# A change to a kernel

A Trainium2 kernel in Tile. Each change is traced through the code before it is run; then its result is given, and at the end why.

## The inputs

From the reference program:

~~~python
kernel_name = 'mk_seq_preln_d1_jaxref_r4_86b858'
def setup_inputs(seed: int=0):
    np.random.seed(seed)
    _w = jnp.asarray
    def _L0_attn_setup():
        import math
        import jax, jax.numpy as jnp
        import numpy as np
        N_EMBD = 256
        N_HEAD = 16
        HEAD_DIM = N_EMBD // N_HEAD
        def alibi_slopes(n_heads):
            start = 2.0 ** (-2.0 ** (-(math.log2(n_heads) - 3)))
            return np.array([start * start ** i for i in range(n_heads)], dtype=np.float32)
        key = jax.random.key(seed)
        k1, k2, k3 = jax.random.split(key, 3)
        B, T, C = (2, 512, N_EMBD)
        x = jax.random.normal(k1, (B, T, C), dtype=jnp.float32)
        w_attn = jax.random.normal(k2, (3 * C, C), dtype=jnp.float32) * (1.0 / math.sqrt(C))
        w_proj = jax.random.normal(k3, (C, C), dtype=jnp.float32) * (1.0 / math.sqrt(C))
        return {'x': x, 'w_attn': w_attn, 'w_proj': w_proj}
    _L0_attn_in = _L0_attn_setup()
    def _L0_ffn_setup():
        import jax, jax.numpy as jnp
        import numpy as np
        H = 16
        E = 8
        EPS = 1e-05
        def _layernorm(x, g, b):
            mu = jnp.mean(x, axis=-1, keepdims=True)
            var = jnp.mean(jnp.square(x - mu), axis=-1, keepdims=True)
            return (x - mu) * jax.lax.rsqrt(var + EPS) * g + b
        key = jax.random.key(seed)
        T, B, C = (256, 8, 256)
        ks = jax.random.split(key, 12)
        s = 0.02
        return {'x': jax.random.normal(ks[0], (T, B, C), jnp.float32), 'in_proj_w': jax.random.normal(ks[1], (3 * C, C), jnp.float32) * s, 'in_proj_b': jnp.zeros((3 * C,), jnp.float32), 'out_w': jax.random.normal(ks[2], (C, C), jnp.float32) * s, 'out_b': jnp.zeros((C,), jnp.float32), 'ln1_g': jnp.ones((C,), jnp.float32), 'ln1_b': jnp.zeros((C,), jnp.float32), 'router_w': jax.random.normal(ks[3], (E, C), jnp.float32) * s, 'router_b': jnp.zeros((E,), jnp.float32), 'w1': jax.random.normal(ks[4], (E, C, C), jnp.float32) * s, 'b1': jnp.zeros((E, C), jnp.float32), 'w2': jax.random.normal(ks[5], (E, C, C), jnp.float32) * s, 'b2': jnp.zeros((E, C), jnp.float32), 'ln2_g': jnp.ones((C,), jnp.float32), 'ln2_b': jnp.zeros((C,), jnp.float32)}
    _L0_ffn_in = _L0_ffn_setup()
    _d = {'L0_attn_x': _L0_attn_in['x'], 'L0_attn_w_attn': _L0_attn_in['w_attn'], 'L0_attn_w_proj': _L0_attn_in['w_proj'], 'L0_ffn_in_proj_w': _L0_ffn_in['in_proj_w'], 'L0_ffn_in_proj_b': _L0_ffn_in['in_proj_b'], 'L0_ffn_out_w': _L0_ffn_in['out_w'], 'L0_ffn_out_b': _L0_ffn_in['out_b'], 'L0_ffn_ln1_g': _L0_ffn_in['ln1_g'], 'L0_ffn_ln1_b': _L0_ffn_in['ln1_b'], 'L0_ffn_router_w': _L0_ffn_in['router_w'], 'L0_ffn_router_b': _L0_ffn_in['router_b'], 'L0_ffn_w1': _L0_ffn_in['w1'], 'L0_ffn_b1': _L0_ffn_in['b1'], 'L0_ffn_w2': _L0_ffn_in['w2'], 'L0_ffn_b2': _L0_ffn_in['b2'], 'L0_ffn_ln2_g': _L0_ffn_in['ln2_g'], 'L0_ffn_ln2_b': _L0_ffn_in['ln2_b']}
    _x0 = _d['L0_attn_x']
    _d['L0_attn_x'] = jax.random.normal(jax.random.fold_in(jax.random.key(seed), 1), (4, 1024, 256), dtype=_x0.dtype)
    del _x0
    return _d
~~~

## The kernel

This version passes the check below. Parts that the changes do not touch are left out, as marked.

~~~python
import math
from contextlib import ExitStack
import concourse.bass as bass
import concourse.tile as tile
from concourse import mybir
from concourse._compat import with_exitstack
F32 = mybir.dt.float32
BF16 = mybir.dt.bfloat16
I32 = mybir.dt.int32
AF = mybir.ActivationFunctionType
ALU = mybir.AluOpType
AX = mybir.AxisListType
PSUM = bass.MemoryType.PSUM
P = 128
B, T, C = 4, 1024, 256
H, D, E = 16, 16, 8
S = 32
G = H // 4
NT = T // P
CC = C // P
QC = 512
EPS = 1e-5
W = 256
PC = W // P
NC = T // W
# ... lines 26 to 28 left out
N_COLUMNS = NT * B
# ... lines 30 to 45 left out
KQ_BUFS = 2
# ... lines 47 to 49 left out
SUMS_BY, INVERTED_BY, Y_BY, DIVIDED_BY, PROJECTED_BY = 7.0, 14.0, 18.0, 29.0, 31.0
EXP_ZERO = -126 * math.log(2.0)
IDENT, MASK_Q, MASK_K, K_ROWS, SLOPES, Q_ROW, IOTA, EARLIER = (
    0, P, 2 * P, 3 * P, 3 * P + T, 3 * P + T + G, 3 * P + T + G + 1, 3 * P + T + G + 1 + E,
# ... lines 54 to 58 left out
def general_layer(ctx: ExitStack, tc: tile.TileContext, x, wq, wk, wv, wp, w_in, w_out, w_r,
# ... lines 60 to 65 left out
    xs = [keep.tile([P, NT, C], F32, tag=f"x{b}", name=f"x{b}") for b in range(B)]
    x_in = lambda b: x[b].rearrange("(n p) c -> p n c", p=P)
    half = NT // 2
# ... lines 69 to 77 left out
    wq_sb = load("wq", wq, [P, CC, G * P], nc.scalar, pad)
    wk_sb = load("wk", wk, [P, CC, G * P], nc.scalar, pad)
# ... lines 80 to 82 left out
    wp_sb = load("wp", wp, [P, CC, C], into=pad)
# ... lines 84 to 99 left out
    def row(at, n=C):
        return row_sb[:, at:at + n]
    def normalised(dst, src, n, name):
        stats = small.tile([P, NT, 6], F32, tag="stats", name=f"stats_{name}")
        mv = small.tile([P, NT, 2], F32, tag="mv", name=f"mv_{name}")
        rstd = small.tile([P, NT], F32, tag="rstd", name=f"rstd_{name}")
# ... lines 106 to 122 left out
    with first as part:
# ... lines 124 to 130 left out
        for n in range(2):
            v = pad.tile([P, NT, H, S], F32, tag=f"v{n}", name=f"v{n}")
            nc.gpsimd.memset(v, 0.0)
            nc.gpsimd.memset(v[:, :, :, D:D + 1], 1.0)
            values.append(v)
            m = pad.tile([P, NT, P], F32, tag=f"low{n}", name=f"low{n}")
            nc.gpsimd.memset(m, 0.0)
            lowest.append(m)
        turned, ready = {}, {}
        def prepare(b):
# ... lines 141 to 153 left out
            for i in range(NT):
# ... lines 155 to 166 left out
        def largest(b, g):
# ... lines 168 to 191 left out
            part_low = small.tile([P, 2, NT, 4], F32, tag="part_low", name=f"low_{name}")
            nc.gpsimd.memset(part_low[:, 1, :half], 3e38)
            for i in range(NT):
# ... lines 195 to 230 left out
        def attend(b, g, ys):
# ... lines 232 to 234 left out
            for c in range(T // QC):
# ... lines 236 to 245 left out
                for kb in range(n_k):
                    own = kb >= half * c
                    off = (kb - half * c) * P if own else 0
                    for pair in range(2):
# ... lines 250 to 262 left out
                        waiting.append((kb, off, pair, pt))
# ... lines 264 to 268 left out
                yt = act.tile([P, QC], F32, tag="yt", name=f"yt_{name}")
                nc.scalar.copy(yt, pv)
                pm = ps_m.tile([P, 4, 4, S], F32, tag="m", name=f"yp_{name}")
                for i in range(4):
                    nc.tensor.transpose(
                        pm[:, i].rearrange("p j s -> p (j s)"), yt[:, i * P:(i + 1) * P], ident
# ... lines 275 to 286 left out
        def project(b, ys):
            for c in range(T // QC):
                yc = act.tile([P, CC, QC], F32, tag="yc", name=f"yc_{b}_{c}", bufs=1)
                flipped(yc, ys[c], ps_m, "m", f"ycp_{b}_{c}", nc.vector.tensor_copy)
                for i in range(half):
                    pm = ps_m.tile([P, QC], F32, tag="m", name=f"op_{b}_{c}")
                    for cc in range(CC):
                        nc.tensor.matmul(
                            pm[:, :C], yc[:, cc, i * P:(i + 1) * P], wp_sb[:, cc],
                            start=cc == 0, stop=cc == CC - 1,
                        )
                    at = xs[b][:, c * half + i]
                    nc.vector.tensor_tensor(at, at, pm[:, :C], ALU.add)
# ... lines 300 to 309 left out
        for b in range(B):
# ... lines 311 to 314 left out
            for g in range(G):
                nxt = ahead(b + (g + 1) // G, (g + 1) % G)
# ... lines 317 to 319 left out
            project(b, ys)
    with ExitStack() as part:
        wts = part.enter_context(pool("wts", 1))
        act = part.enter_context(pool("fact", 2))
# ... lines 324 to 335 left out
        state = [dict() for _ in range(NT)]
        def front(i):
# ... lines 338 to 417 left out
            before = act.tile([P, B, E, E], F32, tag="before", name=f"before_{i}", bufs=1)
# ... lines 419 to 447 left out
        def experts(i):
# ... lines 449 to 451 left out
            for e in range(E):
# ... lines 453 to 468 left out
                st["he"].append(he)
# ... lines 470 to 494 left out
        for _ in front(0):
            pass
        for i in range(NT):
            nxt = front(i + 1) if i + 1 < NT else iter(())
# ... lines 499 to 522 left out
def fast_layer(ctx: ExitStack, tc: tile.TileContext, odd, x, wq, wk, wv, wp, w_in, w_out, w_r,
               w1, b1, w2, b2, rows, consts, pick, out):
    halves = {}
    def span(ap):
        row = ap.ap[0][0]
        lo = ap.offset % row if row else ap.offset
        return ap.tensor.name, lo, lo + sum((n - 1) * step for step, n in list(ap.ap)[1:])
    def told(ins, operands):
        spans = [span(ap) for ap in operands]
        mine = [(seen, lo // QC) for name, lo, _ in spans for seen in [halves.get(name)] if seen]
        spans = [s for s in spans if s[0] not in halves]
        for seen, half in mine:
            for other, theirs in seen[1 - half]:
                if other.engine != ins.ins.engine and not any(
                    a == b and lo <= up and down <= hi
                    for a, lo, hi in spans for b, down, up in theirs
                ):
                    tc.declare_no_dep(ins.ins, other, reason="another bank of the pair")
            seen[half].append((ins.ins, spans))
    nc = Core(tc.nc, told)
    pool = lambda name, bufs, **k: tc.tile_pool(name=name, bufs=bufs, **k)
    keep = ctx.enter_context(pool("keep", 1))
    small = ctx.enter_context(pool("small", 4))
    dram = ctx.enter_context(pool("dram", 1, space=bass.MemoryType.DRAM))
    xpool = ctx.enter_context(pool("xpool", X_BUFS))
    fact = ctx.enter_context(pool("fact", 1))
    ends = ctx.enter_context(pool("ends", 1))
    ctx.enter_context(tc.manual_schedule())
    attention = ExitStack()
    pad = attention.enter_context(pool("pad", 1))
    act = attention.enter_context(pool("act", 1))
    probs = attention.enter_context(pool("probs", N_PROBS))
    ps_s = attention.enter_context(pool("ps_s", 1, space=PSUM))
    def const(name, shape, dtype=F32, into=keep):
        return into.tile(shape, dtype, tag=name, name=name)
    def load(name, src, shape, engine=nc.sync, into=keep):
        t = const(name, shape, into=into)
        engine.dma_start(t, src)
        return t
    half_of, n_pairs, taken = [], [0], []
    tail_banks = []
    def pair_of_banks(name):
        half_of.clear()
        n_pairs[0] += 1
        taken.append(n_pairs[0] % 4)
        return ps_s.tile([P, 2, QC], F32, tag=f"s{n_pairs[0] % 4}", name=name)
    def bank(name):
        if tail_banks:
            return tail_banks[0].tile([P, QC], F32, tag="m", name=name)
        if half_of:
            return half_of.pop()
        pair = pair_of_banks(name)
        halves[pair.tensor.name] = [], []
        half_of.append(pair[:, 1])
        return pair[:, 0]
    batches = [(c, b) for c in range(NC) for b in range(B)]
# ... lines 579 to 584 stand in the diff
        t = xpool.tile([P, PC, C], F32, tag="x", name=f"x_{c}_{b}")
        nc.sync.dma_start(
            t, x[b].rearrange("(n p) c -> p n c", p=P)[:, PC * c:PC * (c + 1)]
        )
        xs[c, b] = t
    low_con = load("low_con", consts[:, SLOPES:], [P, N_CONST - SLOPES], nc.scalar)
    con = lambda at, n=1: low_con[:, at - SLOPES:at - SLOPES + n]
    load_x(0)
    ident = load("ident", consts[:, IDENT:IDENT + P], [P, P], nc.scalar)
    slotted = fact.tile([P, 2, CC, G * P], F32, tag="qkv", name="slotted")
    nc.sync.dma_start(slotted[:, 0], wq)
    nc.scalar.dma_start(slotted[:, 1], wk)
    wv_sb = load("wv", wv, [P, CC, C], into=pad)
    load_x(1)
    load_x(2)
    q_by = const("q_by", [P, G])
    nc.vector.memset(q_by, 0.0)
    for j in range(4):
        r = j * S + D
        nc.scalar.dma_start(q_by[r + 1:r + 2], consts[r:r + 1, SLOPES:SLOPES + G])
    mask = fact.tile([P, P], F32, tag="sc", name="mask")
    nc.scalar.dma_start(mask, consts[:, MASK_Q:MASK_Q + P])
    wp_sb = load("wp", wp, [P, CC, C], into=ends)
    w_in_sb = const("w_in", [P, CC, 3 * C + E])
    nc.sync.dma_start(w_in_sb[:, :, :3 * C], w_in)
    w_out_sb = const("w_out", [P, CC, C + E])
    nc.sync.dma_start(w_out_sb[:, :, :C], w_out)
    w_r_sb = load("w_r", w_r, [P, CC, E])
    columns = const("columns", [P, 4, CC])
    for k, at in enumerate((G1, B1, B_OUT, B_IN + 2 * C)):
        nc.sync.dma_start(columns[:, k], rows[at:at + C].rearrange("(c p) -> p c", p=P))
    row_sb = load("rows", rows[G1:].partition_broadcast(P), [P, N_ROWS - G1])
    def row(at, n=C):
        return row_sb[:, at - G1:at - G1 + n]
    def wide(a):
        return a.unsqueeze(1).to_broadcast([P, B] + list(a.shape)[1:])
    minus_half = const("minus_half", [P, 1])
    nc.vector.memset(minus_half, -0.5)
    at_row = con(Q_ROW)
    number_i = const("number_i", [P, 1], I32)
    nc.gpsimd.iota(number_i, pattern=[[0, 1]], base=0, channel_multiplier=1)
    pos = fact.tile([P, T], F32, tag="pr", name="pos", bufs=2)
    nc.gpsimd.iota(
        pos, pattern=[[1, T]], base=-T // 2, channel_multiplier=0,
        allow_small_or_imprecise_dtypes=True,
    )
    q_pos = const("q_pos", [P, W], into=pad)
    nc.gpsimd.tensor_copy(q_pos, pos[:, :W])
    values = [const(f"v{n}", [P, NT, VS], into=pad) for n in range(2)]
    own_e_i = const("own_e_i", [P, 1], I32)
    nc.vector.tensor_single_scalar(own_e_i, number_i, E - 1, op=ALU.bitwise_and)
    nc.vector.tensor_single_scalar(number_i, number_i, S - 1, op=ALU.bitwise_and)
    number = const("number", [P, 1])
    nc.vector.tensor_copy(number, number_i)
    own_e = const("own_e", [P, 1])
# ... lines 640 to 642 left out
    at_block = const("at_block", [P, NT])
    steep = const("steep", [P, NT])
    for i in range(NT):
# ... lines 646 to 648 left out
    k_by = const("k_by", [P, G])
    nc.vector.tensor_scalar(other, at_row, 4.0, None, ALU.mult)
    nc.vector.tensor_scalar(k_by, con(SLOPES, G), other, None, ALU.mult)
    nc.vector.tensor_scalar(other, at_row, -1.0, 1.0, ALU.mult, ALU.add)
    slots = [const(f"slots{g}", [P, W + T], into=pad) for g in range(G)]
    def key_rows(g, lo, hi, engine):
        engine.tensor_scalar(
            slots[g][:, W + lo:W + hi], pos[:, lo:hi], k_by[:, g:g + 1], is_one, ALU.mult, ALU.add
        )
        if g == 0:
            for i in range(lo // P, hi // P):
                late = slots[g][:, W + i * P + P // 2:W + (i + 1) * P]
                engine.tensor_scalar(late, late, at_block[:, i:i + 1], None, ALU.add)
    def query_rows(c, g):
        qt = slots[g][:, :W]
        nc.vector.tensor_scalar(qt, q_pos, float(c * W), other, ALU.add, ALU.mult)
        nc.vector.tensor_scalar(qt, qt, at_row, q_by[:, g:g + 1], ALU.add, ALU.mult)
        if g == 0:
            for n in range(PC):
                early = qt[:, n * P:n * P + P // 2]
                i = PC * c + n
# ... lines 670 to 676 left out
        stats, mv, _ = tiles
# ... lines 678 to 680 left out
        _, mv, rstd = tiles
# ... lines 682 to 707 left out
    k_of = [dram.tile([C, W + T], F32, tag=f"k_{b}", name=f"k_{b}") for b in range(B)]
    v_of = [dram.tile([P, NT, VS], F32, tag=f"v_{b}", name=f"v_{b}") for b in range(B)]
    y_of, r_of = (
        [
            dram.tile(shape + [size * P], F32, tag=f"{name}_{u}", name=f"{name}_{u}")
            for u, (n, i, size) in enumerate(units)
        ]
        for name, shape in (("y", [G, P]), ("r", [H]))
    )
    all_sums = const("sums", [P, B * NT * H])
    sums, at = [], 0
    for n, i, size in units:
        sums.append(all_sums[:, at:at + size * H])
        at += size * H
    wqk = const("wqk", [P, 2, CC, C], into=pad)
    held = {}
    def x_norm(n, stage):
        c, b = batches[n]
        src = lambda i: xs[c, b][:, i]
        if stage == 0:
            held["norm", n] = norm_stats(src, PC, f"x_{n}", "_x")
        elif stage == 1:
            norm_root(held["norm", n][1], PC)
        else:
            xn = act.tile([P, PC, C], F32, tag="xn", name=f"xn_{n}")
            norm_apply(lambda i: xn[:, i], src, PC, *held.pop(("norm", n)), f"x_{n}")
            held["xn", n] = xn
    def turn(n):
        xn = held.pop(("xn", n))
        xt = act.tile([P, CC, W], F32, tag="xt", name=f"xt_{n}", bufs=2)
        pm = bank(f"xtp_{n}")
        for cc in range(CC):
            for i in range(PC):
                nc.tensor.transpose(
                    pm[:, cc * W + i * P:cc * W + (i + 1) * P],
# ... lines 743 to 745 left out
        held["xt", n] = xt
    def project_qk(n, half):
        c, b = batches[n]
        xt = held["xt", n]
        pm = bank(f"qkp_{n}_{half}")
        for k in range(2):
            for cc in range(CC):
                nc.tensor.matmul(
                    pm[:, k * W:(k + 1) * W], wqk[:, k, cc, half * P:(half + 1) * P],
                    xt[:, cc], start=cc == 0, stop=cc == CC - 1,
                )
        kq = act.tile([P, 2, W], F32, tag=f"kq{half}", name=f"kq_{n}_{half}", bufs=KQ_BUFS)
        nc.vector.tensor_copy(kq.rearrange("p k w -> p (k w)"), pm)
        rows_ = slice(half * P, (half + 1) * P)
        if c == 0:
            held["kq", n, half] = kq
            nc.sync.dma_start(k_of[b][rows_, :2 * W], kq.rearrange("p k w -> p (k w)"))
        else:
            own = k_of[b][rows_, :W]
            both = bass.AP(own.tensor, own.offset, [own.ap[0], ((c + 1) * W, 2), (1, W)])
            nc.sync.dma_start(both, kq)
    def value(n):
        c, b = batches[n]
        xt, vt = held.pop(("xt", n)), values[b % 2]
        pm = bank(f"vp_{n}")
        for i in range(PC):
# ... lines 772 to 776 left out
        own = vt[:, PC * c:PC * (c + 1)]
        nc.scalar.copy(
            own[:, :, 0:H * VD].rearrange("p n (h d) -> p n h d", d=VD)[:, :, :, 0:D],
            pm.rearrange("p (n h d) -> p n h d", n=PC, d=D),
        )
        (nc.sync if c else nc.scalar).dma_start(v_of[b][:, PC * c:PC * (c + 1)], own)
    def load_values(u):
        n, i, _ = units[u]
        c, b = batches[n]
        known = NT if i else PC * c
        if known:
            nc.sync.dma_start(values[b % 2][:, :known], v_of[b][:, :known])
    def fill_slots(u, g):
        n, i, _ = units[u]
        c, b = batches[n]
        if b == 0 and c and i == 0:
            query_rows(c, g)
        for j in range(4):
            at, row_ = slice(j * S, j * S + D), (4 * g + j) * D
            n_cols = W + (c + 1) * W
            src = k_of[b][row_:row_ + D, :n_cols]
            if c == 0:
                row_ = (4 * (g % 2) + j) * D
                src = held["kq", n, g // 2][row_:row_ + D].rearrange("p k w -> p (k w)")
            queue = nc.scalar if u == 0 and j % 2 else nc.sync
            queue.dma_start(slots[g][at, :n_cols], src)
    def blocks_of(u, r):
        n, i, size = units[u]
        first = batches[n][0] * PC + i
        some = QC // (size * P)
        return [
            (kb, max(0, kb - first) * P)
            for kb in range(some * r, min(some * (r + 1), first + size))
        ]
    def n_rounds(u):
        n, i, size = units[u]
        return -(-(batches[n][0] * PC + i + size) // (QC // (size * P)))
    def score(u, g, r):
        n, i, size = units[u]
        name = f"{u}_{g}_{r}"
        kt = slots[g][:, W:]
        qt = slots[g][:, i * P:(i + size) * P]
# ... lines 819 to 821 left out
        for kb, off in blocks_of(u, r):
            to = width + size * P - off
# ... lines 824 to 831 left out
        for pair in range(2):
# ... lines 833 to 836 left out
            pts.append(pt)
        if own:
            for pt in pts:
                blocks = pt.rearrange("p j (n q) -> p j n q", q=W)[:, :, :, 0:P]
                if size == 1:
                    blocks = pt[:, :, width - P:width].unsqueeze(2)
                nc.gpsimd.affine_select(
                    blocks, blocks, pattern=[[0, 2], [0, size], [1, P]],
# ... lines 845 to 847 left out
    def weigh(rounds_):
        parts = []
        for u, g, r, pts in rounds_:
            if not parts or parts[-1][0] != (u, g):
                parts.append(((u, g), []))
            parts[-1][1].append((r, pts))
        pm = pair_of_banks("pv_{}_{}_{}".format(*rounds_[0][:3]))[:, 0]
        for k, ((u, g), of_part) in enumerate(parts):
            n, i, size = units[u]
            c, b = batches[n]
            vt = values[b % 2]
            pv = pm[:, k * W:k * W + size * P]
# ... lines 860 to 863 left out
            for m, (kb, off, pts, first) in enumerate(blocks):
                at_p = 0 if first else at_p
                to = at_p + size * P - off
# ... lines 867 to 874 left out
        for k, ((u, g), of_part) in enumerate(parts):
            n, i, size = units[u]
            c = batches[n][0]
            pv = pm[:, k * W:k * W + size * P]
            if of_part[0][0] == 0 and g % 2 == 0:
                held["yt", g // 2] = ends.tile(
                    [P, 2, W], F32, tag="yt", name=f"yt_{u}_{g}", bufs=2
                )
            yt = held["yt", g // 2][:, :, :size * P]
            if of_part[0][0] == 0:
                nc.scalar.copy(yt[:, g % 2], pv)
            else:
                nc.vector.tensor_tensor(yt[:, g % 2], yt[:, g % 2], pv, ALU.add)
            if g % 2 and of_part[-1][0] == n_rounds(u) - 1:
                (nc.sync if c else nc.scalar).dma_start(
                    y_of[u][g - 1:g + 1].rearrange("g p w -> p g w"), yt
# ... lines 891 to 893 left out
    def load_sums(u):
        part_of_row = units[u][2] * H
        nc.sync.dma_start(
            sums[u], heads_of(u)[:, D].rearrange("h (k w) -> h k w", w=part_of_row)
        )
    def invert(u):
        width = units[u][2] * H
        inverse = small.tile([P, H * W // P], F32, tag="inverse", name=f"inverse_{u}", bufs=2)
        nc.vector.reciprocal(inverse[:, :width], sums[u])
        nc.sync.dma_start(
            r_of[u].rearrange("h (k w) -> (h k) w", w=width), inverse[:, :width]
        )
    def load_y(u):
        width = units[u][2] * P
        yc, su = (
            ends.tile([P, CC, W], F32, tag=tag, name=f"{tag}_{u}", bufs=2)[:, :, :width]
            for tag in ("yc", "su")
        )
        some = P // D
        for cc in range(CC):
            at = slice(some * cc, some * (cc + 1))
            nc.sync.dma_start(
                su[:, cc], r_of[u][at].unsqueeze(1).to_broadcast([some, D, width])
            )
            nc.sync.dma_start(yc[:, cc], heads_of(u)[at, :D])
        held["y", u] = yc, su
    def divide(u):
        yc, su = held["y", u]
        nc.vector.tensor_tensor(yc, yc, su, ALU.mult)
    def add_attended(u, pm):
        n, i, size = units[u]
        at = xs[batches[n]][:, i:i + size].rearrange("p n c -> p (n c)")
        nc.vector.tensor_tensor(at, at, pm[:, :size * C], ALU.add)
    def project(u):
        yc, _ = held.pop(("y", u))
        pm = bank(f"op_{u}")
        for i in range(units[u][2]):
            for cc in range(CC):
                nc.tensor.matmul(
                    pm[:, i * C:(i + 1) * C], yc[:, cc, i * P:(i + 1) * P], wp_sb[:, cc],
                    start=cc == 0, stop=cc == CC - 1,
                )
        add_attended(u, pm)
    slot_sum = const("slot_sum", [P, P])
    nc.gpsimd.memset(slot_sum, 0.0)
    for j in range(4):
        at = slice(j * S, (j + 1) * S)
        nc.gpsimd.tensor_copy(slot_sum[at, at], at_row[at].to_broadcast([S, S]))
    def load_slotted():
        held["wp"] = []
        for pair in range(G // 2):
            w = xpool.tile([P, 2, C], F32, tag="x", name=f"wp_slots{pair}")
            nc.gpsimd.memset(w, 0.0)
            for j in range(4):
                nc.sync.dma_start(
                    w[j * S:j * S + D],
# ... lines 950 to 971 stand in the diff
        if dtype is I32:
            return n
        t = const(name, shape, dtype, into)
        nc.vector.tensor_copy(t, n)
        return t
    lower = const("lower", [P, P], BF16)
    ones_bf = const("ones_bf", [P, P], BF16)
    one_e = const("one_e", [P, E])
    b_bf = [const(f"b{k}_bf", [P, C], BF16) for k in (1, 2)]
    in_bf = const("in_bf", [P, C], BF16)
    out_bf = const("out_bf", [P, C + E], BF16)
    given = [const(f"given{n}", [P, 2 * C]) for n in range(EARLY)]
    row_no = numbered("row_no", [P, 1], [[0, 1]], up=1)
    places = numbered("places", [P, P], [[1, P]])
    def prepare():
        nc.vector.tensor_scalar(lower, mask, -1.0, None, ALU.is_lt)
        nc.vector.memset(ones_bf, 1.0)
        nc.vector.memset(one_e, 1.0)
        for t in b_bf + [in_bf, out_bf]:
            nc.vector.memset(t, 0.0)
        for t in given:
            nc.gpsimd.memset(t, 0.0)
    class Routing:
        def __init__(self):
            self.placed = 0
        def prepare(self):
            self.so_far = const("so_far", [P, E], BF16)
            nc.vector.memset(self.so_far, 0.0)
            self.rows_of = dram.tile([N_COLUMNS * P, 2 * C], F32, tag="rows", name="rows")
            self.numbers = numbered("numbers", [P, N_TILES], [[1, N_TILES]])
            self.firsts = numbered("firsts", [P, len(FIRST) * B], [[P, len(FIRST) * B]])
            self.row_of = numbered("row_of", [P, N_COLUMNS], [[1, N_COLUMNS]])
            self.expert, self.rank = (
                const(name, [P, NT, B]) for name in ("expert", "rank")
            )
            self.by_128, self.left, self.tile_of, self.late = (
                const(name, [P, N_COLUMNS]) for name in ("by_128", "left", "tile_of", "late")
            )
            self.own = const("own", [P, N_COLUMNS, E])
            self.at_place = const("at_place", [P, len(FIRST) * B, P], BF16)
        def split(self, lo, hi):
            flat = self.rank.rearrange("p k t -> p (k t)")[:, lo:hi]
            whole = keep.tile([P, hi - lo], I32, tag="whole", name=f"whole{lo}")
            nc.vector.tensor_copy(whole, flat)
            nc.vector.tensor_single_scalar(whole, whole, 7, op=ALU.logical_shift_right)
            by = self.by_128[:, lo:hi]
            nc.vector.tensor_copy(by, whole)
            nc.vector.scalar_tensor_tensor(
                self.left[:, lo:hi], by, -float(P), flat, ALU.mult, ALU.add
            )
        def spread_first(self, lo, hi):
            self.split(lo, hi)
            self.spread(self.at_place[:, lo:hi], lo, hi)
        def spread(self, at_place, lo, hi):
# ... lines 1026 to 1037 left out
        def count_first(self):
            pm = bank("counts")
# ... lines 1040 to 1051 left out
        def count_all(self, hot):
            self.all = bank("counts_all")[:, :E]
# ... lines 1054 to 1148 left out
        def tabulate(self, n, first, end, tile_of, whose):
# ... lines 1150 to 1177 left out
            if n == 0:
                who = table("who_f", [P, 3, n_tiles])
                yield "D", 1.2
                pm = bank("who_first")[:, :3 * n_tiles].rearrange("p (a n) -> p a n", n=n_tiles)
# ... lines 1182 to 1187 left out
            else:
                at_place, n_first = late["at_place"], len(FIRST) * B
                self.spread(at_place[:, B:], N_COLUMNS - B, N_COLUMNS)
                pm = bank("who")[:, :3 * n_tiles].rearrange("p (a n) -> p a n", n=n_tiles)
# ... lines 1192 to 1230 left out
            tiles_to_do.extend(Tile(t, j) for j in range(n_tiles))
            tables.append(t)
# ... lines 1233 to 1238 left out
    def prepare_biases(stage):
        if stage == 0:
            b1_rows = fact.tile([E, C], F32, tag="equal", name="b1_rows")
# ... lines 1242 to 1245 left out
            b2_rows = fact.tile([E, C], F32, tag="before", name="b2_rows")
            nc.scalar.dma_start(b2_rows, b2)
            b_row = fact.tile([1, 2 * C], F32, tag="u", name="b_row", bufs=2)
# ... lines 1249 to 1252 left out
            held["biases"] = (
# ... lines 1254 to 1257 left out
        src, three = held["biases"][stage - 1]
# ... lines 1259 to 1261 left out
        rest = fact.tile([n, width], F32, tag="pr", name="rest", bufs=2)
        nc.vector.tensor_copy(rest, src)
        pieces = fact.tile([n, 3, width], BF16, tag="turned", name="pieces", bufs=TURNED)
# ... lines 1265 to 1270 left out
    def prepare_router(stage):
        gain, shift, b_out, b_v = (columns[:, k].unsqueeze(2) for k in range(4))
        if stage == 0:
# ... lines 1274 to 1278 left out
            router["turned"] = fact.tile([P, CC, C], F32, tag="ctx", name="turned_w")
            pm = bank("turned_w")
# ... lines 1281 to 1287 left out
            flat = router["flat"] = fact.tile(
# ... lines 1289 to 1295 left out
        if stage == 2:
            pm = bank("passed")
# ... lines 1298 to 1302 left out
            passed = fact.tile([P, C + E], F32, tag="ctx", name="passed")
# ... lines 1304 to 1310 left out
        pm = bank("router")
# ... lines 1312 to 1332 left out
    def front(i, fact, more, last):
        xi = [xs[i // PC, t] for t in range(B)]
        at_x = lambda t: xi[t][:, i % PC]
# ... lines 1336 to 1341 left out
        u_ = fact.tile([P, B, C + E], F32, tag="u", name=f"u_{i}", bufs=1 + more)
# ... lines 1343 to 1347 left out
        def flipped(src, name):
            dst = fact.tile(
                [P, CC, QC], F32, tag="turned", name=f"{name}_{i}", bufs=TURNED if more else 2
            )
            for cc in range(CC):
                pt = bank(f"{name}p_{i}_{cc}")
# ... lines 1354 to 1367 left out
        left_x[i // PC] += 1
        yield "DQ" if more else "D", 2.8
        qkv = fact.tile([P, B, 3 * C + E], F32, tag="qkv", name=f"qkv_{i}")
        def projected_qkv(t, lo, hi):
            pq = bank(f"qkvp_{i}_{t}")[:, :hi - lo]
# ... lines 1373 to 1396 left out
        sc = fact.tile([P, B, B, H], F32, tag="sc", name=f"sc_{i}")
        for t in range(B):
# ... lines 1399 to 1401 left out
            pr = fact.tile([P, B, C], F32, tag="pr", name=f"pr_{i}_{t}", bufs=2)
# ... lines 1403 to 1421 left out
        def weighted(t):
            pr = fact.tile([P, B, C], F32, tag="pr", name=f"pv_{i}_{t}", bufs=2)
# ... lines 1424 to 1430 left out
        if last:
            ct = fact.tile(
                [P, CC, QC], F32, tag="turned", name=f"ct_{i}", bufs=TURNED if more else 2
            )
            def turned_sum(t, pr):
                pt = bank(f"ctp_{i}_{t}")[:, :C].rearrange("p (c q) -> p c q", q=P)
# ... lines 1437 to 1452 left out
        else:
            ctx_ = fact.tile([P, B, C], F32, tag="ctx", name=f"ctx_{i}")
# ... lines 1455 to 1459 left out
        if more:
            held.pop(("qkv",))
        if not last:
            if i < PC * (NC - 2):
# ... lines 1464 to 1468 left out
        for t in range(B):
            pm = bank(f"ao_{i}_{t}")[:, :C + E]
# ... lines 1471 to 1492 left out
        yield "P", 1.0 if i >= NT - 2 else 2.3
        norm_apply(
            lambda t: u[:, t], lambda t: u[:, t], B, mv, rstd, f"h_{i}", scalar=i >= NT - 2
# ... lines 1496 to 1507 left out
        before = fact.tile([P, B, E, E], F32, tag="before", name=f"before_{i}")
        equal = fact.tile([P, B, E, E], F32, tag="equal", name=f"equal_{i}")
# ... lines 1510 to 1535 left out
        pm = bank(f"place_{i}")
# ... lines 1537 to 1562 left out
    class Tile:
# ... lines 1564 to 1601 left out
        def stages(self):
# ... lines 1603 to 1632 left out
            if late["n_oe"] % 2 == 0:
                if late["wide"] and late["n_oe"] % 4:
                    late["oe"] = bank(f"oe_{name}").rearrange("p (k c) -> p k c", c=C)
# ... lines 1636 to 1648 left out
    def finish_tiles(two):
# ... lines 1650 to 1661 left out
        for k, t in enumerate(two):
# ... lines 1663 to 1669 left out
            os.append(o)
# ... lines 1671 to 1683 left out
    class Experts:
# ... lines 1685 to 1688 left out
        def fetch(self):
            self.step += 1
            if tiles_to_do and self.n_fetched - self.n_finished < len(given):
# ... lines 1692 to 1697 left out
                self.fetched.append((t, self.step))
        def finish(self):
# ... lines 1700 to 1705 left out
            if len(self.done) >= n:
                two, self.done = self.done[:n], self.done[n:]
                self.finishing.append((len(two), finish_tiles(two)))
# ... lines 1709 to 1714 left out
        def advance(self, finish=True):
# ... lines 1716 to 1725 left out
            for it in last + self.under_way[::-1]:
                t, stages = it
                if next(stages, self) is self:
                    self.under_way.remove(it)
                    self.done.append(t)
# ... lines 1731 to 1740 left out
    queue, running = [], []
    to_load, left_x = [], [0] * NC
    def load_next():
        while to_load and (
            to_load[0] < X_BUFS or left_x[(to_load[0] - X_BUFS) // B] == PC
# ... lines 1746 to 1765 left out
    def start_fronts():
        while queue and len(running) < 2:
            running.append(Running(queue.pop(0)))
# ... lines 1769 to 1776 left out
                    continue
                on = {"E": "DVE", "P": "DVE", "N": "ACT"}.get(kind)
                if it.ready > max(now, time[on] if on else 0.0) + EARLY_BY:
                    continue
                if on == "DVE" and time["DVE"] > now + AHEAD:
                    continue
                if kind == "R":
                    it.ready = max(now, it.ready) + ROOT
                else:
                    it.ready = busy(on, it.cost if on == "DVE" else 0.5, it.ready)
                left = True
                it.next()
                if it.kind == "end":
                    running.remove(it)
    def take_D(cost):
        for it in list(running):
            while it.kind[0] in "Dd":
                if it.kind == "DQ" and ("qkv",) in held:
                    break
                if it.kind != "d" and it.ready > time["PE"] + EARLY_BY:
                    break
                if cost and cost + it.cost > D_SLOT:
                    break
                if it.kind == "DQ":
                    held["qkv",] = True
                cost += it.cost
                end = product(it.cost, it.next)
                it.ready = max(end + READ, time["DVE"])
            if it.kind == "end":
                running.remove(it)
    begins = [0]
    for u in range(len(units)):
        begins.append(begins[-1] + G * n_rounds(u) // 2)
    of_E, of_D = {}, {}
    def at_E(k, what, cost=0.0):
        of_E.setdefault(k, []).append((cost, what))
    def at_D(k, cost, what):
        of_D.setdefault(k, []).append((cost, what))
    def slots_of(n, half):
        return lambda: [fill_slots(n, 2 * half + k) for k in range(2)]
    for u, (n, i, size) in enumerate(units):
        c, b = batches[n]
        q = begins[u - 1] if u else -2
        e = begins[u + 1]
        if u == n:
            if n > 2:
                at_E(2 * begins[n - 3], lambda n=n: to_load.append(n))
            for k in range(3):
                at_E(2 * q - 7 + k, lambda n=n, k=k: x_norm(n, k), (1.0, 0.0, 0.8)[k])
            at_D(q - 2, 0.9, lambda n=n: turn(n))
            at_D(q - (n == 0), 1.7, lambda n=n: project_qk(n, 0))
            at_D(q + (n > 0), 1.7, lambda n=n: project_qk(n, 1))
            at_D(q + 2, 1.7, lambda n=n: value(n))
        if u > 1:
            at_E(2 * q + 1, lambda u=u: load_values(u))
# ... lines 1832 to 1838 stand in the diff
            (DIVIDED_BY, divide, 0.5),
# ... lines 1840 to 1859 stand in the diff
            query_rows(0, g)
    def clear_values(v):
        nc.gpsimd.memset(v, 0.0)
        nc.gpsimd.memset(
            v[:, :, 0:H * VD].rearrange("p n (h d) -> p n h d", d=VD)[:, :, :, D:VD], 1.0
        )
    def compact_weights():
        for k, copy in enumerate((nc.scalar.copy, nc.gpsimd.tensor_copy)):
            copy(
                wqk[:, k].rearrange("p c (h d) -> p (c h) d", d=D),
                slotted[:, k].rearrange("p c (h s) -> p (c h) s", s=S)[:, :, :D],
            )
    for k in range(2):
        at_E(-7 + 3 * k, lambda k=k: clear_values(values[k]))
    at_E(-9, compact_weights)
    at_E(-8, more_rows)
    for g in range(G):
        at_E(-8, lambda g=g: key_rows(g, 0, W, nc.vector if g else nc.gpsimd))
        at_E(1 + g, lambda g=g: key_rows(g, W, T, nc.vector if g else nc.gpsimd))
    at_E(-5, lambda: [fill_slots(0, g) for g in range(2)])
    at_E(-3, lambda: [fill_slots(0, g) for g in range(2, G)])
    at_E(4, prepare)
    at_E(6, part.prepare)
    for k, at in enumerate((-6, 12, 13, 14, 23)):
        at_E(at, lambda k=k: prepare_biases(k))
    at_D(9, 1.0, lambda: prepare_router(0))
    at_D(10, 1.5, lambda: prepare_router(1))
    at_D(11, 1.2, lambda: prepare_router(2))
    fetching = [True]
    def E_slot(k, some=True):
        for cost, what in of_E.pop(k, []) + pop_due(due_E, time["PE"]):
            what()
            busy("DVE", cost)
        load_next()
        if tables and fetching:
            experts.fetch()
        take_E(some)
    def D_slot(p):
        todo = of_D.pop(p, []) + pop_due(due_D, time["PE"])
        for cost, what in todo:
            product(cost, what)
        take_D(sum(cost for cost, _ in todo))
    for p in range(-6, 0):
        E_slot(2 * p)
        D_slot(p)
        E_slot(2 * p + 1)
    rounds = [
        (u, g, r) for u in range(len(units)) for g in range(G) for r in range(n_rounds(u))
    ]
    waiting, to_fill = [], []
    def columns_of(u, r):
        return sum(units[u][2] * P - off for _, off in blocks_of(u, r))
    def score_next(k):
        u, g, r = rounds[k]
        taken.clear()
        waiting.append((u, g, r, score(u, g, r)))
        end, n = on_tensor(SWITCH + columns_of(u, r) * COLUMN), columns_of(u, r)
        for pair in list(taken):
            pair_free[pair] = busy("ACT", EXP_AT_ALL + 2 * n * EXP, end)
        if r == n_rounds(u) - 1 and u < last_unit:
            to_fill.append((u + 1, g))
    def weigh_next(some):
        taken.clear()
        weigh(some)
        end = on_tensor(SWITCH + sum(columns_of(u, r) for u, _, r, _ in some) * COLUMN)
        read_at(busy("ACT", 0.4, end))
        u, g, r, _ = some[-1]
        if g == G - 1 and r == n_rounds(u) - 1:
            attended(u, time["ACT"])
    def fill():
        while to_fill:
            fill_slots(*to_fill.pop(0))
    for p in range(len(rounds) // 2):
        then = p < len(rounds) // 2 - 1
        score_next(2 * p)
        E_slot(2 * p)
        D_slot(p)
        fill()
        take_E(then)
        score_next(2 * p + 1)
        if len(waiting) > 2:
            weigh_next(waiting[:2])
            del waiting[:2]
        fill()
        E_slot(2 * p + 1, then)
    weigh_next(waiting)
    attention.close()
    half_of.clear()
    tail_banks.append(ctx.enter_context(pool("ps_m", 3, space=PSUM)))
    assert not of_E and not of_D, (sorted(of_E), sorted(of_D))
    for _, what in pop_due(due_E + [], 1e9) + pop_due(due_D + [], 1e9):
        what()
# ... lines 1952 to 1960 stand in the diff
    w1_sb, w2_sb = (const(name, [P, E - 1, CC, C], into=tail) for name in ("w1", "w2"))
    def load_layer(sb, src):
        for lo, hi in ((1, 3), (3, 5), (5, E)):
            nc.sync.dma_start(sb[:, lo - 1:hi - 1], src[:, lo:hi])
    late.update(
        tail=tail, work=work, ps=ps_x, wide=False, n_oe=0, n_out=0, n_hid=0,
        w1=w1_sb.rearrange("p e c f -> p (e c f)"), w2=w2_sb.rearrange("p e c f -> p (e c f)"),
    )
    for k in range(EARLY, N_GIVEN):
        if k < EARLY + X_BUFS - B - G // 2:
            given.append(xpool.tile([P, 2 * C], F32, tag="x", name=f"given{k}"))
        else:
            given.append(const(f"given{k}", [P, 2 * C], into=tail))
    for _ in range(N_OWN):
        experts.fetch()
    fetching.clear()
    load_layer(w1_sb, w1)
    running += [Running(it) for it in queue]
    queue.clear()
    good = ends.tile([P, B * NT * H], F32, tag="yc", name="good", bufs=2)
    n_good = small.tile([P, 1], F32, tag="n_good", name="n_good")
    n_bad = small.tile([P, 1], BF16, tag="n_bad", name="n_bad")
    def check_sums():
        nc.vector.tensor_scalar(good, all_sums, LEAST, None, ALU.is_ge)
        nc.vector.scalar_tensor_tensor(good, all_sums, MOST, good, ALU.is_le, ALU.mult)
        nc.vector.tensor_reduce(n_good, good, AX.X, ALU.add)
        nc.vector.tensor_scalar(
            n_bad, n_good, -1.0, float(B * NT * H), ALU.mult, ALU.add
        )
    of_late = [(LOAD_W2, lambda: load_layer(w2_sb, w2))]
    late["at_place"] = ends.tile([P, 2 * B, P], BF16, tag="su", name="at_places", bufs=2)
    def prepare_rest():
        yield "E", 1.0
        part.prepare_rest(0)
        yield "EC", 2.2
        part.prepare_rest(1)
    threads = [Running(front(NT - 1, fact, 1, True))] + running + [Running(prepare_rest())]
    free = {"PE": 8.0, "DVE": 6.0, "ACT": 2.0, "POOL": 6.0}
    threads[0].ready = 9.0
    engine_of = {"E": "DVE", "P": "DVE", "A": "ACT", "N": "ACT", "R": "POOL", "D": "PE", "d": "PE"}
    def begin(it):
        if it.kind == "DQ" and ("qkv",) in held or it.kind[1:] == "C" and part.placed < NT - 1:
            return 1e9
        return max(it.ready, free[engine_of[it.kind[0]]])
    def take(it, at):
        on, kind, end = engine_of[it.kind[0]], it.kind, at + it.cost
        if kind == "DQ":
            held["qkv",] = True
        free[on] = end
        for cost in it.more:
            free["PE"] = max(free["PE"], at) + cost
        it.next()
        it.ready = end + LAG
        if on == "PE" and it.kind != "d":
            it.ready = end + COPIED
# ... lines 2016 to 2020 left out
        at = tile_begin()
# ... lines 2022 to 2027 left out
        for at, what in list(of_late):
# ... lines 2029 to 2031 left out
        at, _, it = min((begin(it) + FIRST_BY * n, n, it) for n, it in enumerate(threads))
# ... lines 2033 to 2038 left out
    for _ in range(HELD_BACK // 2):
        tile_step(False)
    for _ in part.tabulate_rest():
# ... lines 2042 to 2044 left out
    for _ in range(2):
        experts.fetch()
    n = 0
    while experts.left():
# ... lines 2049 to 2052 left out
        if n == 11:
            pm = bank("n_badp")
# ... lines 2055 to 2068 left out
def _constants():
# ... lines 2070 to 2082 left out
    con[p % S == D + 1, SLOPES:SLOPES + G] = 1.0
# ... lines 2084 to 2088 left out
def kernel(**inputs):
# ... lines 2090 to 2101 left out
    arrays = {
# ... lines 2103 to 2106 left out
        "wp": turned(a["L0_attn_w_proj"]),
# ... lines 2108 to 2123 left out
    args = [
        nc.dram_tensor(k, v.shape, mybir.dt.from_np(v.dtype), kind="ExternalInput").ap()
        for k, v in arrays.items()
    ]
    args.append(nc.dram_tensor("out_0_dram", (B, T, C), F32, kind="ExternalOutput").ap())
# ... lines 2129 to 2132 left out
~~~

## The check

Each version is built for the chip and then run in the instruction-level simulator with its race detector on. The run must end, and the outputs must be finite and agree with the reference within bounds. A version can fail by a data race, a semaphore race, a deadlock, NaN or inf, wrong values, a read of memory that it has not written, or a refusal by the build. The simulator fills memory that was never written with NaN and refuses most reads of bytes that still belong to an earlier tile. Tile gives a tile its slot at its first write; tiles of one tag take their slots in the order in which the code first writes them, while other ready work may be reordered; a deadlock over slots is found when the kernel is built. The race detector takes semaphore waits and drains, with what follows from them, as order. Queue order serves between TensorE's matmuls and transposes, except in the row-tile case below; on another engine it does not order a compute instruction's write after an earlier compute instruction's read, whatever the distance. It also counts as data races, when nothing orders them, two engines on one PSUM bank and 32-partition quadrant, reads included; two matmuls from different row tiles of one tiling mode into one bank and quadrant; and two Pool instructions in which different Q7 cores both read or both write the same 16 partitions, the cores being counted from each operand's start partition. A wait on an engine's compute instruction covers its earlier compute instructions. Most reads of SBUF or PSUM bytes last written under another tensor's name are refused, padding included.

## Change 1, to the kernel above

~~~diff
--- before.py
+++ after.py
@@ -579,6 +579,7 @@
     units = [(n, 0, PC if n < (NC - 1) * B else 1) for n in range(NC * B)]
     units += [(n, i, 1) for i in range(1, PC) for n in range((NC - 1) * B, NC * B)]
     last_unit = len(units) - 1
+    on_chip = ((NC * B - 1), last_unit - 1, last_unit)
     xs = {}
     def load_x(n):
         c, b = batches[n]
@@ -950,22 +951,26 @@
                     wp[:, pair].rearrange("(g j d) c -> j d g c", g=2, d=D)[j],
                 )
             held["wp"].append(w)
-    def normalise(g):
+    def normalise(u, g):
         if g % 2 == 0:
-            held["yn", g // 2] = ends.tile([P, 2, W], F32, tag="su", name=f"yn_{g}", bufs=2)
+            held["yn", g // 2] = (
+                ends.tile([P, 2, W], F32, tag="yc" if g else "su", name=f"yn_{u}_{g}", bufs=2)
+                if u == last_unit else
+                act.tile([P, 2, W], F32, tag=f"kq{g // 2}", name=f"yn_{u}_{g}", bufs=KQ_BUFS)
+            )
         yt, yn = (held[k, g // 2][:, g % 2, :P] for k in ("yt", "yn"))
-        pm = bank(f"sum_{g}")[:, :P]
+        pm = bank(f"sum_{u}_{g}")[:, :P]
         nc.tensor.matmul(pm, slot_sum, yt, start=True, stop=True)
         nc.vector.reciprocal(yn, pm)
         nc.vector.tensor_tensor(yn, yn, yt, ALU.mult)
-    def project_slots():
-        pm = bank(f"op_{last_unit}")
+    def project_slots(u):
+        pm = bank(f"op_{u}")
         for g in range(G):
             nc.tensor.matmul(
                 pm[:, :C], held["yn", g // 2][:, g % 2, :P], held["wp"][g // 2][:, g % 2],
                 start=g == 0, stop=g == G - 1,
             )
-        add_attended(last_unit, pm)
+        add_attended(u, pm)
     def numbered(name, shape, pattern, up=0, base=0, dtype=F32, into=keep):
         n = const(name + "_i", shape, I32, into)
         nc.gpsimd.iota(n, pattern=pattern, base=base, channel_multiplier=up)
@@ -1832,7 +1837,9 @@
     due_E, due_D = [], []
     def attended(u, at):
         size = units[u][2]
-        if u == last_unit:
+        if u in on_chip:
+            if u < last_unit:
+                due_E.append((at + SUMS_BY, 0.0, lambda: load_sums(u)))
             return
         for by, what, cost in (
             (SUMS_BY, load_sums, 0.0), (INVERTED_BY, invert, 0.3), (Y_BY, load_y, 0.0),
@@ -1840,20 +1847,26 @@
         ):
             due_E.append((at + by, cost, lambda what=what: what(u)))
         due_D.append((at + PROJECTED_BY, 0.9 * size, lambda: projected(u)))
+    n_projected = [0] * NT
     def projected(u):
         n, i, size = units[u]
-        c, b = batches[n]
-        project(u)
-        if b == B - 1:
-            queue.extend(front(PC * c + i + k, fact, 1, False) for k in range(size))
+        c = batches[n][0]
+        (project_slots if u in on_chip else project)(u)
+        for k in range(PC * c + i, PC * c + i + size):
+            n_projected[k] += 1
+            if n_projected[k] == B:
+                queue.append(front(k, fact, 1, False))
     def pop_due(due, now):
         some = sorted((it for it in due if it[0] <= now), key=lambda it: it[0])
         for it in some:
             due.remove(it)
         return [(cost, what) for _, cost, what in some]
-    at_E(2 * begins[last_unit] + 1, load_slotted)
-    for g in range(2):
-        at_D(begins[last_unit] + 2 + g, 0.5, lambda g=g: normalise(g))
+    at_E(2 * begins[on_chip[0] - 1], load_slotted)
+    for u in on_chip:
+        for g in range(2 if u == last_unit else G):
+            at_D(begins[u] + 2 + g, 0.5, lambda u=u, g=g: normalise(u, g))
+        if u < last_unit:
+            at_D(begins[u] + 3 + G, 1.8, lambda u=u: projected(u))
     def more_rows():
         nc.vector.tensor_scalar(q_by, q_by, -4.0, at_row, ALU.mult, ALU.add)
         for g in range(G):
@@ -1952,9 +1965,9 @@
     for it in running:
         it.ready = 0.0
     for g in range(2, G):
-        normalise(g)
+        normalise(last_unit, g)
     load_sums(last_unit)
-    project_slots()
+    project_slots(last_unit)
     tail = ctx.enter_context(pool("tail", 1))
     work = ctx.enter_context(pool("work", 2))
     ps_x = ctx.enter_context(pool("ps_x", 1, space=PSUM))
~~~

### Trace

1. The diff in order.
- `on_chip = ((NC * B - 1), last_unit - 1, last_unit)` names three units for the on-chip route.
- `normalise(u, g)` takes `yn` from `act` tags `kq0`/`kq1` for the earlier units. For the last unit it uses `ends` tags `su`/`yc`. The bank names change too.
- `project_slots(u)` reads `held["yn", g // 2]` and `held["wp"]`, then adds into `xs`.
- `attended` keeps only `load_sums` for on-chip units.
- `projected` counts units per row block before it queues fronts.
- `load_slotted` moves earlier. New `at_D` entries call `normalise` and `projected`.
- The tail calls pass `last_unit`.

2. Units. `NC = T // W` = 4, `PC` = 2, `NT` = 8 and `G` = 4. Units 0 to 11 have size 2. Units 12 to 15 are (n, 0, 1), and 16 to 19 are (n, 1, 1) for n = 12..15. So `last_unit` = 19 and `on_chip` = (15, 18, 19), which are (15,0,1), (14,1,1) and (15,1,1). All have size 1, so the `:P` slices fit.

3. Slots. `begins` grows by `G * n_rounds(u) // 2`. Chunk 0 has 1 round, chunk 1 has 2 and chunk 2 has 3, so `begins[4]` = 8, `begins[8]` = 24 and `begins[12]` = 48. For size 1, `QC // P` = 4. Unit 12 has ceil(7/4) = 2 rounds and unit 16 has ceil(8/4) = 2, so each adds 4. Hence `begins[14]` = 56, `begins[15]` = 60, `begins[16]` = 64, `begins[18]` = 72, `begins[19]` = 76 and `begins[20]` = 80. The main loop runs p = 0..79.

4. Is `yt` complete when `normalise` reads it? At p = 0 `waiting` holds two rounds, so nothing is weighed. From p = 1 on, each trip weighs the two rounds of p - 1 after `D_slot(p)`. Unit 15, g, is scored at p = 60 + g and weighed at 61 + g, and `normalise(15, g)` runs in `D_slot(62 + g)`. That is after the weighing. Does unit 16 overwrite `held["yt", 0]` first? Its g = 0 is weighed at p = 65, while unit 15's reads of that key are in slots 62 and 63. Its `held["yt", 1]` arrives at p = 67, after slots 64 and 65. The same offsets hold for units 18 and 19.

5. The `kq` tags. Does a later `kq` tile collide with `yn`? The last `project_qk` is for n = 15, at q + 1 with q = `begins[14]` = 56, so slot 57. The first `yn_15_0` comes at slot 62. The shape [P, 2, W] F32 is the same, and each `yn` half is written at columns :P by the reciprocal before the multiply. `act` is closed only after the loop. The slots depend on releases of earlier readers, which all precede in issue order.

6. `load_slotted` moves from E slot 153 to 112. It takes two tiles of tag `x`. Could it want a slot before x_15 has one? `x_norm(15, 0)` sits at E slot 2·56 - 7 = 105 and needs `xs[3, 3]`, so x_15 is loaded earlier. The two `wp` tiles then replace tiles numbered 16 - `X_BUFS` and 17 - `X_BUFS` if slots rotate. `X_BUFS` is on a left-out line. With 10 or more these are of chunk 1 at the latest, whose fronts are queued about thirty model units after p = 24. The printed lines do not settle this entirely.

7. `attended`. For units 15 and 18 the `y_of` store in `weigh` still runs, so `load_sums(u)` reads written DRAM; `u` is the argument of that call, so the lambda binds correctly. `n_projected` gets one increment per batch: row block 6 from units 12 to 15, block 7 from units 16 to 18. Block 7 reaches 3 and is never queued, and `threads` builds `front(NT - 1, ...)` itself.

8. The lifetime of `held["yn", ...]`. For each u in `on_chip`, `at_D(begins[u] + 2 + g, ...)` places `normalise`, and for u < `last_unit`, `at_D(begins[u] + 3 + G, 1.8, lambda u=u: projected(u))` places the projection.
- Unit 15: normalise in slots 62, 63, 64 and 65, projected in slot 60 + 7 = 67. No other `normalise` runs before slot 74, so both keys are unit 15's.
- Unit 18: normalise in slots 74, 75, 76 and 77, projected in slot 72 + 7 = 79.
- Unit 19: `range(2)` gives g = 0 in slot 78 and g = 1 in slot 79.

9. Does unit 19 replace a key before unit 18 reads it? `normalise(19, 0)` in slot 78 has `g % 2 == 0`, so `held["yn", 0]` becomes a new `ends` tile of tag `su`, name `yn_19_0`. It writes only `[:, 0, :P]` of it. The dictionary key does not carry u.

10. Order inside slot 79. `at_D` appends. The loop over `on_chip` reaches 18 before 19, so `projected(18)` stands ahead of `normalise(19, 1)`. `D_slot` runs the list in that order. `project_slots(18)` then takes `held["yn", 0][:, 0, :P]`, which is unit 19's g = 0, and for g = 1 `held["yn", 0][:, 1, :P]`, which no instruction has yet written under the name `yn_19_0`. Only `held["yn", 1]` is still unit 18's.

11. What stands in those bytes? The slot is one of two of tag `su`. Earlier `su_{u}` tiles of size-1 units were sliced `[:, :, :width]` with width 128, and their DMAs filled `[:, 1, :128]` too. So the stationary operand of the g = 1 matmul covers bytes last written under an earlier tile's name. Dependency tracking could order the later write behind the read, but no write of this tile precedes it.

12. The tail. `normalise(last_unit, 2)` takes a `yc` tile after all due work has been issued, and g = 3 fills its other half. `project_slots(19)` then reads `yn_19_0`, by now filled in both halves. That call is sound, so the fault is confined to unit 18.

13. Weighing. The risk in step 6 depends on an unseen constant and looks unlikely. Steps 8 to 11 hold on every schedule, since they follow from the issue order of Python calls. Besides mixing two units, which would give wrong values, the g = 1 matmul reads a half that its tile has not written. That read is met before any output is compared. The forecast is a refused read of memory that still holds another tile's data.

Verdict before the run: it reads memory that it has not written, or goes out of bounds (chance of passing: 4 in 100).

### Result

The version read memory that it had not written, or went out of bounds.

~~~text
RuntimeError: Attempt to read data for sbuf tensor yn_19_0_7660 (id: 809) accessed memory that's potentially conflicting with
  - su_16_7061 (line 910, id: 763)
~~~

## Trying a fix

Steps 9 to 11 found it: `yn_19_0` (id 809) is the tile that `project_slots(18)` reads in slot 79, and `su_16` (line 910, id 763) owns the unwritten bytes. The key `held["yn", g // 2]` must carry the unit, at its write and both reads.

~~~diff
--- before.py
+++ after.py
@@ -954,10 +954,10 @@
     def normalise(u, g):
         if g % 2 == 0:
-            held["yn", g // 2] = (
+            held["yn", u, g // 2] = (
                 ends.tile([P, 2, W], F32, tag="yc" if g else "su", name=f"yn_{u}_{g}", bufs=2)
                 if u == last_unit else
                 act.tile([P, 2, W], F32, tag=f"kq{g // 2}", name=f"yn_{u}_{g}", bufs=KQ_BUFS)
             )
-        yt, yn = (held[k, g // 2][:, g % 2, :P] for k in ("yt", "yn"))
+        yt, yn = (held[k][:, g % 2, :P] for k in (("yt", g // 2), ("yn", u, g // 2)))
         pm = bank(f"sum_{u}_{g}")[:, :P]
         nc.tensor.matmul(pm, slot_sum, yt, start=True, stop=True)
@@ -968,5 +968,5 @@
         for g in range(G):
             nc.tensor.matmul(
-                pm[:, :C], held["yn", g // 2][:, g % 2, :P], held["wp"][g // 2][:, g % 2],
+                pm[:, :C], held["yn", u, g // 2][:, g % 2, :P], held["wp"][g // 2][:, g % 2],
                 start=g == 0, stop=g == G - 1,
             )
~~~

`project_slots(18)` now finds both of unit 18's own tiles, each with both halves written in slots 74 to 77. They stand in `kq0` and `kq1`, which no later tile takes before `act` closes, so no slot count or space total changes. Unit 19 reads its `su` and `yc` tiles in the tail. What remains is a second fault hidden by the first, most likely around the earlier `load_slotted` or the earlier fronts. Chance of passing: 87 in 100.

The patched version passed the check.

The run confirms that keying `yn` by unit clears the refused read and that no second fault showed, the early `load_slotted` included; the patched version was not run on a chip. The patch cures the fault by keeping unit 18's tiles reachable. It adds no order and gives up no part of the change. By the code, `projected(18)` one slot earlier, ahead of `normalise(19, 0)`, would also serve.

## Why change 1 failed

The deciding rule is the check's, shown by the message: most reads of an earlier tile's bytes under a new name are refused, this matmul's among them. A Python dictionary entry replaced before its last read hands that read the wrong tile, whatever order Tile then keeps between instructions. Before the change only `last_unit` used the key, so it had one owner.

By the code, a chip would be harmed too (not run): unit 18's projection would mix unit 19's half with stale reciprocals.

The trace in hindsight. The forecast of the trace was right; steps 8 to 11 decided it. One false phrase, in step 11: "no write of this tile precedes it". `normalise(19, 0)` writes `[:, 0, :P]` of `yn_19_0` in slot 78; only the `[:, 1, :P]` half is unwritten at the read. The slot arithmetic recounts correctly. Step 6 rested on the left-out `X_BUFS` and on a guess about when fronts run. The patched version keeps the early `load_slotted` and passes, so that doubt is settled for the check.

To carry over. When a helper that served one unit is extended to several, and its results pass through a dictionary, lay out each key's writes and reads by slot, in append order within a slot, and check that the next unit does not replace the entry before the last read.
